# A change to a kernel

A Trainium2 kernel in Tile for eight cores. Each change is traced through the code before it is run; then its result is given, and at the end why.

## The inputs

From the reference program:

~~~python
kernel_name = 'mk_conv_seq_d2_conv_nchw128_r2_251faa'
~~~

The reference program's inputs, by name, type and shape, before any split over the cores:

~~~text
x: bfloat16 [8, 64, 64, 64]
L0_conv_k_td: bfloat16 [9, 64, 64]
L0_conv_k_dt: bfloat16 [9, 64, 64]
L0_conv_k_lr: bfloat16 [9, 64, 64]
L0_conv_k_rl: bfloat16 [9, 64, 64]
L1_conv_w_fc1: bfloat16 [16, 64]
L1_conv_ln1_w: bfloat16 [16]
L1_conv_ln1_b: bfloat16 [16]
L1_conv_w_fc2: bfloat16 [1600, 16]
L1_conv_ln2_w: bfloat16 [64]
L1_conv_ln2_b: bfloat16 [64]
L1_conv_w_expand: bfloat16 [256, 64]
L1_conv_w_shrink: bfloat16 [64, 256]
L1_conv_grn_gamma: bfloat16 [256]
L1_conv_grn_beta: bfloat16 [256]
~~~

## The kernel

This version passes the check below.

~~~python
import contextlib
from concourse import bass, mybir
from concourse.libnrt import PhysicalAddress, get_dma_mask_from_physical, logical_to_physical_core_id
from concourse.masks import make_identity
F32 = mybir.dt.float32
BF = mybir.dt.bfloat16
ALU = mybir.AluOpType
ACT = mybir.ActivationFunctionType
AX = mybir.AxisListType
CHUNKS = [(0, 256), (256, 256), (512, 512), (1024, 512), (1536, 512)]
def input_shard_spec():
    return {"x": (("core_a", "core_b", "hbm"), None, None, None)}
def route(src_rank, arm):
    base = arm.logical - arm.logical % 8
    s = logical_to_physical_core_id(base + src_rank, arm.node_id_4, trn_type="TRN2")
    d = logical_to_physical_core_id(base, arm.node_id_4, trn_type="TRN2")
    return get_dma_mask_from_physical(s, d), PhysicalAddress.from_phys(d, node_id=arm.node_id_4)
def kernel(tc, ins, outs):
    nc = tc.nc
    ins = {k: v[tuple(slice(None) for _ in v.shape)] for k, v in ins.items()}
    out = outs[0][tuple(slice(None) for _ in range(4))]
    x = ins["x"]
    xf = x.rearrange("b c h w -> (b c) (h w)")
    with tc.sbuf_pool(name="main", bufs=1) as P, contextlib.ExitStack() as scope:
        O = P.tile([128, 2048], BF, name="O")
        every = P.tile([128, 7 * 2048], BF, name="every")
        raw = P.tile([128, 4096], BF, name="raw")
        Y = P.tile([128, 64, 36], BF, name="Y")
        Z = P.tile([128, 68, 36], BF, name="Z")
        R = P.tile([128, 32, 64], BF, name="R")
        Q = P.tile([128, 2, 34, 36], BF, name="Q")
        W = {}
        kn = ["L0_conv_k_td", "L0_conv_k_dt", "L0_conv_k_lr", "L0_conv_k_rl"]
        for n in kn:
            W[n] = P.tile([128, 5, 128], BF, name="W" + n)
        def load_w(n, e0, e1):
            k = ins[n].rearrange("t i o -> i t o")
            w = W[n][:].rearrange("p d (e o) -> p (d e) o", e=2)
            e0.dma_start(out=w[0:64, 0:9, :], in_=k)
            e1.dma_start(out=w[64:128, 1:10, :], in_=k)
        def load_x(h0, h1, e0, e1):
            e0.dma_start(out=raw[64:128, h0 * 64:h1 * 64], in_=xf[:, h0 * 64:h1 * 64])
            e1.dma_start(out=raw[0:64, h0 * 64:h1 * 64 - 1], in_=xf[:, h0 * 64 + 1:h1 * 64])
        load_w(kn[0], nc.sync, nc.gpsimd)
        load_x(0, 8, nc.scalar, nc.sync)
        for n in kn:
            nc.vector.memset(W[n][0:64, 4, 64:128], 0.0)
            nc.vector.memset(W[n][64:128, 0, 0:64], 0.0)
        nc.vector.memset(Y[:, :, 0:2], 0.0)
        nc.vector.memset(Y[:, :, 34:36], 0.0)
        load_x(8, 64, nc.sync, nc.scalar)
        nc.gpsimd.memset(Z[:, 2:66, 0:2], 0.0)
        nc.gpsimd.memset(Z[:, 2:66, 34:36], 0.0)
        nc.gpsimd.memset(Z[:, 0:2, :], 0.0)
        nc.gpsimd.memset(Z[:, 66:68, :], 0.0)
        nc.gpsimd.memset(Q[:, :, 0, :], 0.0)
        nc.gpsimd.memset(Q[:, :, 33, :], 0.0)
        fc1 = P.tile([16, 128], BF, name="fc1")
        fst = P.tile([125, 13, 16], BF, name="fst")
        ln1 = P.tile([16, 2], BF, name="ln1")
        ln2 = P.tile([64, 2], BF, name="ln2")
        wex = P.tile([128, 2, 64], BF, name="wex")
        wsh = P.tile([64, 256], BF, name="wsh")
        grn = P.tile([128, 2, 2], BF, name="grn")
        load_w(kn[1], nc.sync, nc.sync)
        f2 = ins["L1_conv_w_fc2"]
        nc.sync.dma_start(out=fst[:, 0:12, :], in_=f2[0:1500].rearrange("(i p) r -> p i r", p=125))
        nc.sync.dma_start(out=fst[0:100, 12, :], in_=f2[1500:1600])
        nc.sync.dma_start(out=wex[:], in_=ins["L1_conv_w_expand"].rearrange("(g p) c -> p g c", p=128))
        nc.sync.dma_start(out=wsh[:], in_=ins["L1_conv_w_shrink"])
        for p in range(2):
            nc.sync.dma_start(out=fc1[:, 64 * p:64 * p + 64], in_=ins["L1_conv_w_fc1"])
        for i, n in enumerate(["L1_conv_ln1_w", "L1_conv_ln1_b"]):
            nc.sync.dma_start(out=ln1[:, i:i + 1], in_=ins[n].rearrange("(c a) -> c a", a=1))
        for i, n in enumerate(["L1_conv_ln2_w", "L1_conv_ln2_b"]):
            nc.sync.dma_start(out=ln2[:, i:i + 1], in_=ins[n].rearrange("(c a) -> c a", a=1))
        for i, n in enumerate(["L1_conv_grn_gamma", "L1_conv_grn_beta"]):
            nc.sync.dma_start(out=grn[:, i, :], in_=ins[n].rearrange("(g c) -> c g", g=2))
        for n in kn[2:]:
            load_w(n, nc.sync, nc.sync)
        ident = P.tile([128, 128], BF, name="ident")
        m32 = P.tile([128, 32], BF, name="m32")
        c16 = P.tile([16, 16], BF, name="c16")
        rep = P.tile([16, 128], BF, name="rep")
        selq = P.tile([128, 4], BF, name="selq")
        bmask = P.tile([128, 128], BF, name="bmask")
        b1m = P.tile([128, 128], BF, name="b1m")
        ones = P.tile([128, 128], F32, name="ones")
        mhalf = P.tile([128, 8], F32, name="mhalf")
        phalf = P.tile([128, 2], F32, name="phalf")
        f1c = P.tile([128, 128], F32, name="f1c")
        lnr = P.tile([128, 2], F32, name="lnr")
        fcr = P.tile([125, 13, 128], BF, name="fcr")
        Tp = P.tile([128, 64, 7, 7], BF, name="Tp")
        F = P.tile([128, 2, 3, 3, 128], BF, name="F")
        ln2f = P.tile([64, 1], F32, name="ln2f")
        mh = P.tile([64, 2, 128], BF, name="mh")
        weS = P.tile([64, 256], BF, name="weS")
        weT = P.tile([64, 256], BF, name="weT")
        weZ = P.tile([128, 2, 2, 256], BF, name="weZ")
        wsT = P.tile([128, 2, 128], BF, name="wsT")
        be = P.tile([128, 2], F32, name="be")
        bs = P.tile([128, 1], F32, name="bs")
        gam = P.tile([128, 2], F32, name="gam")
        warm = P.tile([128, 1], BF, name="warm")
        colsum = P.tile([128, 64], F32, name="colsum")
        psum01 = P.tile([128, 1], F32, name="psum01")
        make_identity(nc, ident[:])
        nc.gpsimd.tensor_add(m32[:], ident[:, 0:32], ident[:, 32:64])
        nc.gpsimd.tensor_add(m32[:], m32[:], ident[:, 64:96])
        nc.gpsimd.tensor_add(m32[:], m32[:], ident[:, 96:128])
        nc.gpsimd.tensor_scalar(c16[:], ident[0:16, 0:16], -1.0 / 16, 1.0 / 4096, ALU.add, ALU.mult)
        for t, v in ((selq, 0.0), (bmask, 0.0), (rep, 0.0), (ones, 1.0 / 64), (mhalf, -0.5), (phalf, 0.5), (f1c, 0.0), (fcr, 0.0), (Tp, 0.0), (F, 0.0), (weZ, 0.0)):
            nc.gpsimd.memset(t[:], v)
        for k in range(4):
            s = slice(32 * k, 32 * k + 32)
            nc.gpsimd.memset(selq[s, k:k + 1], 1.0 / 64)
            nc.gpsimd.memset(bmask[s, s], 1.0)
            nc.gpsimd.tensor_copy(rep[:, 32 * k:32 * k + 16], ident[0:16, 0:16])
        for h in range(2):
            nc.gpsimd.tensor_scalar(
                mh[:, h, :].rearrange("p (k c) -> p k c", c=32),
                ident[0:64, 32 * h:32 * h + 32].rearrange("p (k c) -> p k c", k=1).to_broadcast([64, 4, 32]), -1.0 / 64, None, ALU.add)
        def prep(PP):
            for k in range(4):
                nc.gpsimd.tensor_copy(fcr[:, 0:12, 32 * k:32 * k + 16], fst[:, 0:12, :])
                nc.gpsimd.tensor_copy(fcr[0:100, 12, 32 * k:32 * k + 16], fst[0:100, 12, :])
                yield
            t1 = PP.tile([128, 512], F32, name="t1", tag="t")
            nc.tensor.matmul(t1[:, 0:16], fc1[:], c16[:], start=True, stop=True)
            for k in range(4):
                nc.scalar.copy(f1c[:, 32 * k:32 * k + 16], t1[:, 0:16])
            yield
            t1b = PP.tile([128, 512], F32, name="t1b", tag="t")
            nc.tensor.matmul(t1b[:, 0:2], rep[:], ln1[:], start=True, stop=True)
            nc.scalar.copy(lnr[:], t1b[:, 0:2])
            yield
            nc.gpsimd.tensor_scalar(b1m[:], bmask[:], lnr[:, 1:2], None, ALU.mult)
            yield
            for k in range(4):
                tt = PP.tile([128, 512], F32, name="tt", tag="t")
                blocks = range(4 * k, min(4 * k + 4, 13))
                for j in blocks:
                    rows = 125 if j < 12 else 100
                    nc.tensor.matmul(tt[:, 125 * (j - 4 * k):125 * (j - 4 * k) + rows], fcr[0:rows, j, :], ident[0:rows, 0:rows], start=True, stop=True)
                    yield
                nch = 20 if k < 3 else 4
                nc.scalar.copy(Tp[:, 20 * k:20 * k + nch, 1:6, 1:6], tt[:, 0:25 * nch].rearrange("p (c a b) -> p c a b", a=5, b=5))
                yield
            for g in range(2):
                t2 = PP.tile([128, 512], F32, name="t2", tag="t")
                nc.tensor.matmul(t2[0:64, 0:128], wex[:, g, :], ident[:], start=True, stop=True)
                nc.scalar.copy(weT[:, 128 * g:128 * g + 128], t2[0:64, 0:128])
                yield
                t3 = PP.tile([128, 512], F32, name="t3", tag="t")
                nc.tensor.matmul(t3[:, 0:64], wsh[:, 128 * g:128 * g + 128], ident[0:64, 0:64], start=True, stop=True)
                nc.scalar.copy(wsT[:, g, 0:64], t3[:, 0:64])
                nc.scalar.copy(wsT[:, g, 64:128], t3[:, 0:64])
                yield
            nc.scalar.copy(ln2f[:], ln2[:, 0:1])
            nc.scalar.mul(weS[:], weT[:], ln2f[:])
            t4 = PP.tile([128, 512], F32, name="t4", tag="t")
            for g in range(2):
                nc.tensor.matmul(t4[:, g:g + 1], weT[:, 128 * g:128 * g + 128], ln2[:, 1:2], start=True, stop=True)
            nc.scalar.copy(be[:], t4[:, 0:2])
            nc.gpsimd.tensor_copy(gam[:], grn[:, 0, :])
            yield
            t5 = PP.tile([128, 512], F32, name="t5", tag="t")
            for g in range(2):
                nc.tensor.matmul(t5[:, 0:1], wsT[:, g, :], grn[:, 1, g:g + 1], start=(g == 0), stop=(g == 1))
            nc.scalar.copy(bs[:], t5[:, 0:1])
            yield
            for h in range(2):
                t6 = PP.tile([128, 512], F32, name="t6", tag="t")
                nc.tensor.matmul(t6[:, 0:256], mh[:, h, :], weS[:], start=True, stop=True)
                for k in range(4):
                    s = slice(32 * k, 32 * k + 32)
                    nc.scalar.copy(weZ[s, k & 1, h, :], t6[s, 0:256])
                    yield
            for k in range(4):
                ph, pw = k >> 1, k & 1
                s = slice(32 * k, 32 * k + 32)
                for dw in range(3):
                    for ow in range(2):
                        b = 2 * (dw - 1) + pw - ow + 2
                        if not 0 <= b <= 4:
                            continue
                        for h in range(2):
                            eng = nc.gpsimd.tensor_copy if h else nc.scalar.copy
                            for oh in range(2):
                                a = 2 * (0 - 1) + ph - oh + 2
                                eng(F[s, h, dw, :, 64 * oh + 32 * ow:64 * oh + 32 * ow + 32],
                                    Tp[s, 32 * h:32 * h + 32, a + 1:a + 6:2, b + 1].rearrange("p c d -> p d c"))
                        yield
            nc.scalar.activation(warm[:], be[:, 0:1], ACT.Gelu)
            yield
        hsq = P.tile([128, 1], F32, name="hsq")
        hv = P.tile([128, 1], F32, name="hv")
        hr = P.tile([128, 1], F32, name="hr")
        h1 = P.tile([128, 1], F32, name="h1")
        L0 = P.tile([128, 128], F32, name="L0")
        L = P.tile([128, 128], BF, name="L")
        wc = P.tile([128, 2, 3, 3, 128], BF, name="wc")
        G = P.tile([128, 2, 64, 64], BF, name="G")
        ss = P.tile([128, 2, 10], F32, name="ss")
        with tc.psum_pool(name="pv", bufs=1) as PV:
            hp = PV.tile([128, 16], F32, name="hp", tag="v")
            wps = PV.tile([128, 512], F32, name="wps", tag="rp")
            with tc.psum_pool(name="pscan", bufs=4) as PS, tc.psum_pool(name="pprep", bufs=2) as PP, tc.sbuf_pool(name="kscan", bufs=2) as KS:
                def keep(n, prev, reps=12):
                    nc.tensor.matmul(wps[:, 0:32 * reps], W[n][:, 2, :], prev[:, 2:34].rearrange("p (a m) -> p a m", a=1).to_broadcast([128, reps, 32]), start=True, stop=True)
                def junk(dep):
                    nc.tensor.matmul(wps[:], W[kn[3]][:, 2, :], Z[:, 2:18, 2:34], start=True, stop=True)
                def step(n, prev, new, cur, rev, acc=None):
                    ps = PS.tile([128, 32], F32, name="ps")
                    order = list(range(5))
                    if rev:
                        order = order[::-1]
                    for i, d in enumerate(order):
                        nc.tensor.matmul(ps[:], W[n][:, d, :], prev[:, d:d + 32], start=(i == 0), stop=(i == 4))
                    keep(n, prev)
                    kw = {} if acc is None else {"accum_out": acc}
                    nc.vector.scalar_tensor_tensor(out=new, in0=ps[:], scalar=0.0, in1=cur, op0=ALU.max, op1=ALU.add, **kw)
                def rawrow(h):
                    return raw[:, h * 64:h * 64 + 64:2]
                todo = prep(PP)
                nc.vector.tensor_copy(Y[:, 0, 2:34], rawrow(0))
                k = 0
                for h in range(1, 64):
                    step(kn[0], Y[:, h - 1, :], Y[:, h, 2:34], rawrow(h), k & 1)
                    k += 1
                    if h >= 36:
                        next(todo, None)
                def rephase(h):
                    q, m = h & 1, h >> 1
                    for pw in range(2):
                        dst = Z[64 * (1 - q):64 * (1 - q) + 64, 2 + pw:66:2, 2 + m]
                        src = Y[64 * (1 - pw):64 * (1 - pw) + 64, h, 2:34]
                        if pw == q:
                            nc.scalar.copy(dst, src)
                        else:
                            nc.gpsimd.tensor_copy(dst, src)
                rephase(63)
                for h in range(62, -1, -1):
                    step(kn[1], Y[:, h + 1, :], Y[:, h, 2:34], Y[:, h, 2:34], k & 1)
                    k += 1
                    rephase(h)
                cc = scope.enter_context(tc.collective(replica_groups=[list(range(8))], shared_outs=[every[:]], sems=len(CHUNKS)))
                for w in range(1, 64):
                    step(kn[2], Z[:, 1 + w, :], Z[:, 2 + w, 2:34], Z[:, 2 + w, 2:34], k & 1)
                    k += 1
                    next(todo, None)
                for _ in todo:
                    pass
                Rv = R[:].rearrange("p (m e) w -> p e m w", e=2)
                def column(w):
                    if w >= 2:
                        j = KS.tile([128, 32], BF, name="j")
                        nc.scalar.activation(j[:], Z[:, 2 + w, 2:34], ACT.Copy, accum_out=colsum[:, w:w + 1])
                    for b in range(2):
                        for q in range(2):
                            hf = 1 - q
                            dst = Rv[64 * b:64 * b + 64, q, :, w]
                            src = Z[64 * hf:64 * hf + 64, 2 + w, 2 + 16 * b:18 + 16 * b]
                            if b == hf:
                                nc.scalar.copy(dst, src)
                            else:
                                nc.gpsimd.tensor_copy(dst, src)
                column(63)
                for w in range(62, -1, -1):
                    step(kn[3], Z[:, 3 + w, :], Z[:, 2 + w, 2:34], Z[:, 2 + w, 2:34], k & 1, colsum[:, w:w + 1] if w < 2 else None)
                    k += 1
                    if w == 1:
                        nc.vector.tensor_reduce(out=psum01[:], in_=colsum[:, 1:64], axis=AX.X, op=ALU.add)
                    if w >= 1:
                        column(w)
                    if w % 16 == 0:
                        for kb in range(4):
                            ph, pw = kb >> 1, kb & 1
                            for h in range(2):
                                s0 = 64 * (1 - ph) + 32 * h
                                nc.sync.dma_start(out=Q[32 * kb:32 * kb + 32, h, 1 + w // 2:9 + w // 2, :], in_=Z[s0:s0 + 32, 2 + w + pw:18 + w:2, :])
                column(0)
                for i, c in enumerate((psum01[:], colsum[:, 0:1])):
                    nc.tensor.matmul(hp[:, 0:1], f1c[:], c, start=(i == 0), stop=(i == 1))
                nc.scalar.activation(hsq[:], hp[:, 0:1], ACT.Square)
                nc.vector.tensor_scalar(h1[:], hp[:, 0:1], lnr[:, 0:1], None, ALU.mult)
                nc.vector.tensor_scalar(L0[:], bmask[:], h1[:], None, ALU.mult)
                nc.tensor.matmul(hp[:, 8:9], ones[:], hsq[:], start=True, stop=True)
                for i in range(6):
                    junk(hsq)
                nc.vector.tensor_scalar(hv[:], hp[:, 8:9], 1e-6, None, ALU.add)
                nc.gpsimd.tensor_tensor(hr[:], hv[:], mhalf[:, 0:1], ALU.pow)
                nc.vector.scalar_tensor_tensor(out=L[:], in0=L0[:], scalar=hr[:], in1=b1m[:], op0=ALU.mult, op1=ALU.add)
            with tc.psum_pool(name="pz", bufs=2) as PZ, tc.psum_pool(name="pe", bufs=2) as PE_, tc.sbuf_pool(name="wk", bufs=2) as K:
                mb = m32[:].rearrange("p (k c) -> p k c", k=1).to_broadcast([128, 12, 32])
                for h in range(2):
                    for dw in range(3):
                        i = 3 * h + dw
                        if i % 2 == 0:
                            kp = PE_.tile([128, 2, 512], F32, name="kp", tag="e")
                        nc.tensor.matmul(kp[:, i % 2, 0:384], L[:], F[:, h, dw].rearrange("p a b -> p (a b)"), start=True, stop=True)
                        nc.vector.tensor_mul(
                            wc[:, h, dw].rearrange("p a (k c) -> p (a k) c", c=32),
                            kp[:, i % 2, 0:384].rearrange("p (k c) -> p k c", c=32), mb)
                def conv(q, nw):
                    n = 32 * nw
                    z = PZ.tile([128, 2, 256], F32, name="z")
                    for h in range(2):
                        i = 0
                        for dw in range(3):
                            for dh in range(3):
                                nc.tensor.matmul(z[:, h, 0:n].rearrange("p (w m) -> p w m", m=32), wc[:, h, dw, dh, :],
                                                 Q[:, h, q + dw:q + dw + nw, 1 + dh:33 + dh], start=(i == 0), stop=(i == 8))
                                i += 1
                    sq = K.tile([128, 2, 256], BF, name="sq")
                    zc = K.tile([128, 2, 256], BF, name="zc")
                    nc.scalar.copy(zc[:, :, 0:n], z[:, :, 0:n])
                    nc.vector.tensor_mul(sq[:, :, 0:n], zc[:, :, 0:n], zc[:, :, 0:n])
                    nb = n // 128
                    v = PV.tile([128, 2, 8], F32, name="v", tag="v")
                    for i, t in ((1, zc), (0, sq)):
                        for b in range(nb):
                            for h in range(2):
                                nc.tensor.matmul(v[:, i, 4 * b:4 * b + 4], t[:, h, 128 * b:128 * b + 128], selq[:], start=(h == 0), stop=(h == 1))
                    u2 = K.tile([128, 8], F32, name="u2")
                    nc.scalar.activation(u2[:, 0:4 * nb], v[:, 1, 0:4 * nb], ACT.Square)
                    ve = K.tile([128, 8], F32, name="ve")
                    nc.vector.scalar_tensor_tensor(out=ve[:, 0:4 * nb], in0=v[:, 0, 0:4 * nb], scalar=1e-6, in1=u2[:, 0:4 * nb], op0=ALU.add, op1=ALU.subtract)
                    rs = K.tile([128, 8], BF, name="rs")
                    nc.vector.tensor_scalar(ve[:, 0:4 * nb], ve[:, 0:4 * nb], 1e-6, None, ALU.max)
                    nc.gpsimd.tensor_tensor(rs[:, 0:4 * nb], ve[:, 0:4 * nb], mhalf[:, 0:4 * nb], ALU.pow)
                    return q, nw, zc, rs
                def rest(q, nw, zc, rs, k, last):
                    n = 32 * nw
                    rp = PV.tile([128, 256], F32, name="rp", tag="rp")
                    for b in range(n // 128):
                        for j in range(4):
                            nc.tensor.matmul(rp[32 * j:32 * j + 32, 128 * b:128 * b + 128], rs[:, 4 * b + j:4 * b + j + 1].to_broadcast([128, 32]), ident[:], start=True, stop=True)
                    zn = K.tile([128, 2, 256], BF, name="zn")
                    nc.vector.tensor_mul(zn[:, :, 0:n], rp[:, 0:n].rearrange("p (h f) -> p h f", h=1).to_broadcast([128, 2, n]), zc[:, :, 0:n])
                    for g in range(2):
                        e = PE_.tile([128, 2, 512], F32, name="e", tag="e")
                        ev = e[:, :, 0:2 * n].rearrange("p h (m w e) -> p h e w m", e=2, w=nw)
                        for pw in range(2):
                            for h in range(2):
                                for ph in range(2):
                                    s = slice(64 * ph, 64 * ph + 64)
                                    nc.tensor.matmul(ev[:, ph, pw], weZ[s, pw, h, 128 * g:128 * g + 128], zn[s, h, 0:n], start=(h == 0), stop=(h == 1))
                        ws = slice(2 * q, 2 * q + 2 * nw)
                        gv = G[:, g, :, ws].rearrange("p (m e) w -> p e m w", e=2)
                        nc.scalar.activation(gv, e[:, :, 0:2 * n].rearrange("p e (m w) -> p e m w", w=2 * nw), ACT.Gelu, bias=be[:, g:g + 1])
                        jk = K.tile([128, 64, 16], BF, name="jk")
                        hs = 64 if g == 0 else 32
                        gw = G[:, g, 0:hs, ws]
                        nc.vector.tensor_tensor_reduce(out=jk[:, 0:hs, 0:2 * nw], in0=gw, in1=gw, scale=1.0, scalar=0.0, op0=ALU.mult, op1=ALU.add, accum_out=ss[:, g, k:k + 1])
                        if hs == 32:
                            nc.scalar.activation(jk[:, hs:64, 0:2 * nw], G[:, g, hs:64, ws], ACT.Square, accum_out=ss[:, g, 5 + k:6 + k])
                nc.gpsimd.memset(ss[:, 0, 5:10], 0.0)
                parts = [(28, 4), (20, 8), (12, 8), (4, 8), (0, 4)]
                pend = None
                for k, (q, nw) in enumerate(parts):
                    cur = conv(q, nw)
                    if pend is not None:
                        rest(*pend, k - 1, False)
                    pend = cur
                rest(*pend, 4, True)
                s2 = P.tile([128, 2], F32, name="s2")
                gx = P.tile([128, 2], F32, name="gx")
                gg = P.tile([128, 2], F32, name="gg")
                mn = P.tile([128, 1], F32, name="mn")
                rn = P.tile([128, 1], F32, name="rn")
                sc = P.tile([128, 2], F32, name="sc")
                wf = P.tile([128, 2, 64], BF, name="wf")
                nc.vector.tensor_reduce(out=s2[:], in_=ss[:], axis=AX.X, op=ALU.add)
                nc.gpsimd.tensor_tensor(gx[:], s2[:], phalf[:, 0:2], ALU.pow)
                nc.vector.tensor_add(mn[:], gx[:, 0:1], gx[:, 1:2])
                nc.vector.tensor_mul(gg[:], gx[:], gam[:])
                mp = PV.tile([128, 1], F32, name="mp", tag="v")
                nc.tensor.matmul(mp[:], ones[:], mn[:], start=True, stop=True)
                nc.vector.tensor_scalar(rn[:], mp[:], 0.25, 1e-6, ALU.mult, ALU.add)
                nc.vector.reciprocal(rn[:], rn[:])
                nc.vector.tensor_scalar(sc[:], gg[:], rn[:], 1.0, ALU.mult, ALU.add)
                for g in range(2):
                    nc.vector.tensor_scalar(wf[:, g, :], wsT[:, g, 0:64], sc[:, g:g + 1], None, ALU.mult)
        Gf = G[:].rearrange("p g h w -> p g (h w)")
        Rf = R[:].rearrange("p h w -> p (h w)")
        with tc.psum_pool(name="po", bufs=4) as PO:
            for j, (s0, n) in enumerate(CHUNKS):
                o = PO.tile([128, 512], F32, name="o")
                for b in range(2):
                    for g in range(2):
                        f0 = 2048 * b + s0
                        nc.tensor.matmul(o[64 * b:64 * b + 64, 0:n], wf[:, g, :], Gf[:, g, f0:f0 + n], start=(g == 0), stop=(g == 1))
                nc.vector.scalar_tensor_tensor(out=O[:, s0:s0 + n], in0=o[:, 0:n], scalar=bs[:], in1=Rf[:, s0:s0 + n], op0=ALU.add, op1=ALU.add)
        of = out.rearrange("r c h w -> r c (h w)")
        for arm in tc.SwitchCoreId([mybir.EngineType.Pool, mybir.EngineType.SP]):
            rank = arm.logical % 8
            if rank:
                mask, pa = route(rank, arm)
                for j, (s0, n) in enumerate(CHUNKS):
                    e0 = 7 * s0 + (rank - 1) * n
                    cc.remote_dma(every[:, e0:e0 + n], O[:, s0:s0 + n], remote_sem=cc.sems[j], pid=pa.pnc, routing_id=pa.rid, dma_engine_mask=mask)
            else:
                cc.wait_entry_barrier(synchronizes=[])
                inc = sum(bin(route(r, arm)[0]).count("1") for r in range(1, 8))
                for j, (s0, n) in enumerate(CHUNKS):
                    cc.wait_inc(cc.sems[j], inc, acquire=[every[:, 7 * s0:7 * (s0 + n)]])
                def own(j):
                    s0, n = CHUNKS[j]
                    for b in range(2):
                        nc.sync.dma_start(out=of[0, :, 2048 * b + s0:2048 * b + s0 + n], in_=O[64 * b:64 * b + 64, s0:s0 + n])
                def others(j):
                    s0, n = CHUNKS[j]
                    for b in range(2):
                        nc.sync.dma_start(
                            out=of[1:8, :, 2048 * b + s0:2048 * b + s0 + n].rearrange("r c f -> c r f"),
                            in_=every[64 * b:64 * b + 64, 7 * s0:7 * (s0 + n)].rearrange("p (r f) -> p r f", r=7))
                own(0)
                own(1)
                others(0)
                others(1)
                own(2)
                others(2)
                own(3)
                others(3)
                own(4)
                others(4)
~~~

## The check

Each version is built for the chip and then run in the instruction-level simulator with its race detector on. The run must end, and the outputs must be finite and agree with the reference within bounds. A version can fail by a data race, a semaphore race, a deadlock, NaN or inf, wrong values, a read of memory that it has not written, or a refusal by the build. The simulator fills memory that was never written with NaN and refuses most reads of bytes that still belong to an earlier tile. Tile gives a tile its slot at its first write; tiles of one tag take their slots in the order in which the code first writes them, while other ready work may be reordered; a deadlock over slots is found when the kernel is built.

## Change 1, to the kernel above

~~~diff
--- before.py
+++ after.py
@@ -103,6 +103,8 @@
         bs = P.tile([128, 1], F32, name="bs")
         gam = P.tile([128, 2], F32, name="gam")
         warm = P.tile([128, 1], BF, name="warm")
+        eps = P.tile([128, 1], F32, name="eps")
+        nc.gpsimd.memset(eps[:], 1e-6)
         colsum = P.tile([128, 64], F32, name="colsum")
         psum01 = P.tile([128, 1], F32, name="psum01")
         make_identity(nc, ident[:])
@@ -192,7 +194,7 @@
                                 eng(F[s, h, dw, :, 64 * oh + 32 * ow:64 * oh + 32 * ow + 32],
                                     Tp[s, 32 * h:32 * h + 32, a + 1:a + 6:2, b + 1].rearrange("p c d -> p d c"))
                         yield
-            nc.scalar.activation(warm[:], be[:, 0:1], ACT.Gelu)
+            nc.scalar.activation(warm[:], ones[:, 0:1], ACT.Sqrt)
             yield
         hsq = P.tile([128, 1], F32, name="hsq")
         hv = P.tile([128, 1], F32, name="hv")
@@ -206,11 +208,11 @@
         with tc.psum_pool(name="pv", bufs=1) as PV:
             hp = PV.tile([128, 16], F32, name="hp", tag="v")
             wps = PV.tile([128, 512], F32, name="wps", tag="rp")
+            def junk():
+                nc.tensor.matmul(wps[:], W[kn[3]][:, 2, :], Z[:, 2:18, 2:34], start=True, stop=True)
             with tc.psum_pool(name="pscan", bufs=4) as PS, tc.psum_pool(name="pprep", bufs=2) as PP, tc.sbuf_pool(name="kscan", bufs=2) as KS:
                 def keep(n, prev, reps=12):
                     nc.tensor.matmul(wps[:, 0:32 * reps], W[n][:, 2, :], prev[:, 2:34].rearrange("p (a m) -> p a m", a=1).to_broadcast([128, reps, 32]), start=True, stop=True)
-                def junk(dep):
-                    nc.tensor.matmul(wps[:], W[kn[3]][:, 2, :], Z[:, 2:18, 2:34], start=True, stop=True)
                 def step(n, prev, new, cur, rev, acc=None):
                     ps = PS.tile([128, 32], F32, name="ps")
                     order = list(range(5))
@@ -280,109 +282,218 @@
                             for h in range(2):
                                 s0 = 64 * (1 - ph) + 32 * h
                                 nc.sync.dma_start(out=Q[32 * kb:32 * kb + 32, h, 1 + w // 2:9 + w // 2, :], in_=Z[s0:s0 + 32, 2 + w + pw:18 + w:2, :])
-                column(0)
-                for i, c in enumerate((psum01[:], colsum[:, 0:1])):
-                    nc.tensor.matmul(hp[:, 0:1], f1c[:], c, start=(i == 0), stop=(i == 1))
-                nc.scalar.activation(hsq[:], hp[:, 0:1], ACT.Square)
-                nc.vector.tensor_scalar(h1[:], hp[:, 0:1], lnr[:, 0:1], None, ALU.mult)
-                nc.vector.tensor_scalar(L0[:], bmask[:], h1[:], None, ALU.mult)
-                nc.tensor.matmul(hp[:, 8:9], ones[:], hsq[:], start=True, stop=True)
-                for i in range(6):
-                    junk(hsq)
-                nc.vector.tensor_scalar(hv[:], hp[:, 8:9], 1e-6, None, ALU.add)
-                nc.gpsimd.tensor_tensor(hr[:], hv[:], mhalf[:, 0:1], ALU.pow)
-                nc.vector.scalar_tensor_tensor(out=L[:], in0=L0[:], scalar=hr[:], in1=b1m[:], op0=ALU.mult, op1=ALU.add)
-            with tc.psum_pool(name="pz", bufs=2) as PZ, tc.psum_pool(name="pe", bufs=2) as PE_, tc.sbuf_pool(name="wk", bufs=2) as K:
-                mb = m32[:].rearrange("p (k c) -> p k c", k=1).to_broadcast([128, 12, 32])
-                for h in range(2):
+                pass
+            ms = scope.enter_context(contextlib.ExitStack())
+            ms.enter_context(tc.manual_schedule(engines={mybir.EngineType.PE, mybir.EngineType.Activation, mybir.EngineType.DVE, mybir.EngineType.Pool}))
+            for i, c in enumerate((psum01[:], colsum[:, 0:1])):
+                nc.tensor.matmul(hp[:, 0:1], f1c[:], c, start=(i == 0), stop=(i == 1))
+            for i in range(2):
+                junk()
+            nc.scalar.activation(hsq[:], hp[:, 0:1], ACT.Square)
+            nc.vector.tensor_scalar(h1[:], hp[:, 0:1], lnr[:, 0:1], None, ALU.mult)
+            nc.vector.tensor_scalar(L0[:], bmask[:], h1[:], None, ALU.mult)
+            nc.tensor.matmul(hp[:, 8:9], ones[:], hsq[:], start=True, stop=True)
+            for i in range(4):
+                junk()
+            nc.scalar.activation(hv[:], hp[:, 8:9], ACT.Sqrt, bias=eps[:])
+            nc.scalar.activation(warm[:], be[:, 0:1], ACT.Gelu)
+            column(0)
+            nc.vector.reciprocal(hr[:], hv[:])
+            nc.vector.scalar_tensor_tensor(out=L[:], in0=L0[:], scalar=hr[:], in1=b1m[:], op0=ALU.mult, op1=ALU.add)
+            with tc.psum_pool(name="pz", bufs=2) as PZ, tc.psum_pool(name="pe", bufs=2) as PE_, tc.sbuf_pool(name="wk", bufs=3) as K:
+                parts = [(28, 4), (20, 8), (12, 8), (4, 8), (0, 4)]
+                T = [{} for _ in parts]
+                def A(k, h):
+                    q, nw = parts[k]
+                    n = 32 * nw
+                    t = T[k]
+                    if h == 0:
+                        t["z"] = PZ.tile([128, 2, 256], F32, name="z")
+                    i = 0
                     for dw in range(3):
-                        i = 3 * h + dw
-                        if i % 2 == 0:
-                            kp = PE_.tile([128, 2, 512], F32, name="kp", tag="e")
-                        nc.tensor.matmul(kp[:, i % 2, 0:384], L[:], F[:, h, dw].rearrange("p a b -> p (a b)"), start=True, stop=True)
-                        nc.vector.tensor_mul(
-                            wc[:, h, dw].rearrange("p a (k c) -> p (a k) c", c=32),
-                            kp[:, i % 2, 0:384].rearrange("p (k c) -> p k c", c=32), mb)
-                def conv(q, nw):
-                    n = 32 * nw
-                    z = PZ.tile([128, 2, 256], F32, name="z")
-                    for h in range(2):
-                        i = 0
-                        for dw in range(3):
-                            for dh in range(3):
-                                nc.tensor.matmul(z[:, h, 0:n].rearrange("p (w m) -> p w m", m=32), wc[:, h, dw, dh, :],
-                                                 Q[:, h, q + dw:q + dw + nw, 1 + dh:33 + dh], start=(i == 0), stop=(i == 8))
-                                i += 1
-                    sq = K.tile([128, 2, 256], BF, name="sq")
-                    zc = K.tile([128, 2, 256], BF, name="zc")
-                    nc.scalar.copy(zc[:, :, 0:n], z[:, :, 0:n])
-                    nc.vector.tensor_mul(sq[:, :, 0:n], zc[:, :, 0:n], zc[:, :, 0:n])
-                    nb = n // 128
+                        for dh in range(3):
+                            nc.tensor.matmul(t["z"][:, h, 0:n].rearrange("p (w m) -> p w m", m=32), wc[:, h, dw, dh, :],
+                                             Q[:, h, q + dw:q + dw + nw, 1 + dh:33 + dh], start=(i == 0), stop=(i == 8))
+                            i += 1
+                def Bz(k):
+                    n = 32 * parts[k][1]
+                    t = T[k]
+                    t["zc"] = K.tile([128, 2, 256], BF, name="zc")
+                    nc.scalar.copy(t["zc"][:, :, 0:n], t["z"][:, :, 0:n])
+                def Bs(k):
+                    n = 32 * parts[k][1]
+                    t = T[k]
+                    t["sq"] = K.tile([128, 2, 256], BF, name="sq")
+                    zc = t["zc"][:, :, 0:n]
+                    nc.vector.tensor_mul(t["sq"][:, :, 0:n], zc, zc)
+                def C(k):
+                    t = T[k]
+                    nb = parts[k][1] // 4
                     v = PV.tile([128, 2, 8], F32, name="v", tag="v")
-                    for i, t in ((1, zc), (0, sq)):
+                    for i, d in ((1, t["zc"]), (0, t["sq"])):
                         for b in range(nb):
                             for h in range(2):
-                                nc.tensor.matmul(v[:, i, 4 * b:4 * b + 4], t[:, h, 128 * b:128 * b + 128], selq[:], start=(h == 0), stop=(h == 1))
+                                nc.tensor.matmul(v[:, i, 4 * b:4 * b + 4], d[:, h, 128 * b:128 * b + 128], selq[:], start=(h == 0), stop=(h == 1))
                     u2 = K.tile([128, 8], F32, name="u2")
                     nc.scalar.activation(u2[:, 0:4 * nb], v[:, 1, 0:4 * nb], ACT.Square)
                     ve = K.tile([128, 8], F32, name="ve")
                     nc.vector.scalar_tensor_tensor(out=ve[:, 0:4 * nb], in0=v[:, 0, 0:4 * nb], scalar=1e-6, in1=u2[:, 0:4 * nb], op0=ALU.add, op1=ALU.subtract)
-                    rs = K.tile([128, 8], BF, name="rs")
                     nc.vector.tensor_scalar(ve[:, 0:4 * nb], ve[:, 0:4 * nb], 1e-6, None, ALU.max)
-                    nc.gpsimd.tensor_tensor(rs[:, 0:4 * nb], ve[:, 0:4 * nb], mhalf[:, 0:4 * nb], ALU.pow)
-                    return q, nw, zc, rs
-                def rest(q, nw, zc, rs, k, last):
-                    n = 32 * nw
+                    t["rs"] = K.tile([128, 8], BF, name="rs")
+                    nc.gpsimd.tensor_tensor(t["rs"][:, 0:4 * nb], ve[:, 0:4 * nb], mhalf[:, 0:4 * nb], ALU.pow)
+                def D(k):
+                    t = T[k]
+                    n = 32 * parts[k][1]
+                    rs = t["rs"]
                     rp = PV.tile([128, 256], F32, name="rp", tag="rp")
                     for b in range(n // 128):
                         for j in range(4):
                             nc.tensor.matmul(rp[32 * j:32 * j + 32, 128 * b:128 * b + 128], rs[:, 4 * b + j:4 * b + j + 1].to_broadcast([128, 32]), ident[:], start=True, stop=True)
-                    zn = K.tile([128, 2, 256], BF, name="zn")
-                    nc.vector.tensor_mul(zn[:, :, 0:n], rp[:, 0:n].rearrange("p (h f) -> p h f", h=1).to_broadcast([128, 2, n]), zc[:, :, 0:n])
-                    for g in range(2):
-                        e = PE_.tile([128, 2, 512], F32, name="e", tag="e")
-                        ev = e[:, :, 0:2 * n].rearrange("p h (m w e) -> p h e w m", e=2, w=nw)
-                        for pw in range(2):
-                            for h in range(2):
-                                for ph in range(2):
-                                    s = slice(64 * ph, 64 * ph + 64)
-                                    nc.tensor.matmul(ev[:, ph, pw], weZ[s, pw, h, 128 * g:128 * g + 128], zn[s, h, 0:n], start=(h == 0), stop=(h == 1))
-                        ws = slice(2 * q, 2 * q + 2 * nw)
-                        gv = G[:, g, :, ws].rearrange("p (m e) w -> p e m w", e=2)
-                        nc.scalar.activation(gv, e[:, :, 0:2 * n].rearrange("p e (m w) -> p e m w", w=2 * nw), ACT.Gelu, bias=be[:, g:g + 1])
-                        jk = K.tile([128, 64, 16], BF, name="jk")
-                        hs = 64 if g == 0 else 32
-                        gw = G[:, g, 0:hs, ws]
-                        nc.vector.tensor_tensor_reduce(out=jk[:, 0:hs, 0:2 * nw], in0=gw, in1=gw, scale=1.0, scalar=0.0, op0=ALU.mult, op1=ALU.add, accum_out=ss[:, g, k:k + 1])
-                        if hs == 32:
-                            nc.scalar.activation(jk[:, hs:64, 0:2 * nw], G[:, g, hs:64, ws], ACT.Square, accum_out=ss[:, g, 5 + k:6 + k])
+                    t["zn"] = K.tile([128, 2, 256], BF, name="zn")
+                    nc.vector.tensor_mul(t["zn"][:, :, 0:n], rp[:, 0:n].rearrange("p (h f) -> p h f", h=1).to_broadcast([128, 2, n]), t["zc"][:, :, 0:n])
+                def E(k, g):
+                    t = T[k]
+                    nw = parts[k][1]
+                    n = 32 * nw
+                    t[g] = PE_.tile([128, 2, 512], F32, name="e", tag="e")
+                    ev = t[g][:, :, 0:2 * n].rearrange("p h (m w e) -> p h e w m", e=2, w=nw)
+                    for pw in range(2):
+                        for h in range(2):
+                            for ph in range(2):
+                                s = slice(64 * ph, 64 * ph + 64)
+                                nc.tensor.matmul(ev[:, ph, pw], weZ[s, pw, h, 128 * g:128 * g + 128], t["zn"][s, h, 0:n], start=(h == 0), stop=(h == 1))
+                def ws(k):
+                    q, nw = parts[k]
+                    return slice(2 * q, 2 * q + 2 * nw)
+                def GE(k, g):
+                    nw = parts[k][1]
+                    gv = G[:, g, :, ws(k)].rearrange("p (m e) w -> p e m w", e=2)
+                    nc.scalar.activation(gv, T[k][g][:, :, 0:64 * nw].rearrange("p e (m w) -> p e m w", w=2 * nw), ACT.Gelu, bias=be[:, g:g + 1])
+                def S(k, g, part=None):
+                    n = 2 * parts[k][1]
+                    jk = K.tile([128, 64, 16], BF, name="jk")
+                    hs = {None: slice(0, 64), 0: slice(0, 32), 1: slice(32, 64)}[part]
+                    gw = G[:, g, hs, ws(k)]
+                    if part == 1:
+                        nc.scalar.activation(jk[:, hs, 0:n], gw, ACT.Square, accum_out=ss[:, g, 5 + k:6 + k])
+                    else:
+                        nc.vector.tensor_tensor_reduce(out=jk[:, hs, 0:n], in0=gw, in1=gw, scale=1.0, scalar=0.0, op0=ALU.mult, op1=ALU.add, accum_out=ss[:, g, k:k + 1])
+                kc = K.tile([128, 6, 384], BF, name="kc")
+                kps = [None] * 6
+                def kp(i):
+                    if i % 2 == 0:
+                        kps[i] = kps[i + 1] = PE_.tile([128, 2, 512], F32, name="kp", tag="e")
+                    nc.tensor.matmul(kps[i][:, i % 2, 0:384], L[:], F[:, i // 3, i % 3].rearrange("p a b -> p (a b)"), start=True, stop=True)
+                def mask(i, eng, src):
+                    eng.tensor_mul(wc[:, i // 3, i % 3].rearrange("p a (k c) -> p (a k) c", c=32),
+                                   src.rearrange("p (k c) -> p k c", c=32),
+                                   m32[:].rearrange("p (k c) -> p k c", k=1).to_broadcast([128, 12, 32]))
+                def direct(i):
+                    mask(i, nc.vector, kps[i][:, i % 2, 0:384])
+                def staged(i, eng):
+                    nc.scalar.copy(kc[:, i, :], kps[i][:, i % 2, 0:384])
+                    mask(i, eng, kc[:, i, :])
                 nc.gpsimd.memset(ss[:, 0, 5:10], 0.0)
-                parts = [(28, 4), (20, 8), (12, 8), (4, 8), (0, 4)]
-                pend = None
-                for k, (q, nw) in enumerate(parts):
-                    cur = conv(q, nw)
-                    if pend is not None:
-                        rest(*pend, k - 1, False)
-                    pend = cur
-                rest(*pend, 4, True)
+                for i in range(4):
+                    kp(i)
+                direct(0)
+                staged(1, nc.vector)
+                kp(4)
+                kp(5)
+                staged(4, nc.gpsimd)
+                direct(2)
+                staged(3, nc.vector)
+                staged(5, nc.vector)
+                A(0, 0)
+                A(0, 1)
+                Bz(0)
+                Bs(0)
+                A(1, 0)
+                C(0)
+                A(1, 1)
+                Bz(1)
+                Bs(1)
+                D(0)
+                A(2, 0)
+                C(1)
+                E(0, 0)
+                E(0, 1)
+                GE(0, 0)
+                GE(0, 1)
+                A(2, 1)
+                Bz(2)
+                Bs(2)
+                S(0, 0)
+                S(0, 1, 0)
+                S(0, 1, 1)
+                A(3, 0)
+                D(1)
+                C(2)
+                A(3, 1)
+                Bz(3)
+                Bs(3)
+                E(1, 0)
+                E(1, 1)
+                GE(1, 0)
+                C(3)
+                GE(1, 1)
+                A(4, 0)
+                D(2)
+                A(4, 1)
+                S(1, 1, 1)
+                Bz(4)
+                E(2, 0)
+                E(2, 1)
+                GE(2, 0)
+                S(1, 0)
+                Bs(4)
+                D(3)
+                C(4)
+                GE(2, 1)
+                S(1, 1, 0)
+                S(2, 0)
+                E(3, 0)
+                E(3, 1)
+                GE(3, 0)
+                GE(3, 1)
+                D(4)
+                S(2, 1, 0)
+                E(4, 0)
+                E(4, 1)
+                GE(4, 0)
+                GE(4, 1)
+                S(2, 1, 1)
+                S(3, 1, 1)
+                S(4, 1, 1)
+                S(3, 0)
+                S(3, 1, 0)
+                S(4, 0)
+                S(4, 1, 0)
                 s2 = P.tile([128, 2], F32, name="s2")
                 gx = P.tile([128, 2], F32, name="gx")
                 gg = P.tile([128, 2], F32, name="gg")
                 mn = P.tile([128, 1], F32, name="mn")
                 rn = P.tile([128, 1], F32, name="rn")
-                sc = P.tile([128, 2], F32, name="sc")
+                wg = P.tile([128, 2, 64], F32, name="wg")
                 wf = P.tile([128, 2, 64], BF, name="wf")
+                hps = PV.tile([128, 512], F32, name="hps", tag="rp")
+                def hot(k):
+                    for i in range(k):
+                        nc.tensor.matmul(hps[:], W[kn[3]][:, 2, :], G[:, 1, 0:64, 0:8], start=True, stop=True)
+                hot(4)
                 nc.vector.tensor_reduce(out=s2[:], in_=ss[:], axis=AX.X, op=ALU.add)
                 nc.gpsimd.tensor_tensor(gx[:], s2[:], phalf[:, 0:2], ALU.pow)
                 nc.vector.tensor_add(mn[:], gx[:, 0:1], gx[:, 1:2])
-                nc.vector.tensor_mul(gg[:], gx[:], gam[:])
                 mp = PV.tile([128, 1], F32, name="mp", tag="v")
                 nc.tensor.matmul(mp[:], ones[:], mn[:], start=True, stop=True)
+                hot(3)
+                nc.vector.tensor_mul(gg[:], gx[:], gam[:])
+                for g in range(2):
+                    nc.vector.tensor_scalar(wg[:, g, :], wsT[:, g, 0:64], gg[:, g:g + 1], None, ALU.mult)
                 nc.vector.tensor_scalar(rn[:], mp[:], 0.25, 1e-6, ALU.mult, ALU.add)
                 nc.vector.reciprocal(rn[:], rn[:])
-                nc.vector.tensor_scalar(sc[:], gg[:], rn[:], 1.0, ALU.mult, ALU.add)
-                for g in range(2):
-                    nc.vector.tensor_scalar(wf[:, g, :], wsT[:, g, 0:64], sc[:, g:g + 1], None, ALU.mult)
+                nc.vector.scalar_tensor_tensor(out=wf[:], in0=wg[:], scalar=rn[:], in1=wsT[:, :, 0:64], op0=ALU.mult, op1=ALU.add)
+                ms.close()
         Gf = G[:].rearrange("p g h w -> p g (h w)")
         Rf = R[:].rearrange("p h w -> p (h w)")
         with tc.psum_pool(name="po", bufs=4) as PO:
~~~

### Trace

1. The hunks, in order.
 - Constants: a new `eps` [128,1] F32, set by a Pool memset to 1e-6.
 - End of `prep`: `warm` now gets `Sqrt` of `ones[:, 0:1]` instead of `Gelu` of `be`.
 - `junk` moves out of the scan pools, still writing `wps` (tag "rp").
 - `column(0)` and the `hp` chain move after the scan pools close, inside `tc.manual_schedule` for PE, Activation, DVE and Pool. `hr` comes from `Sqrt` plus `reciprocal`.
 - `conv`/`rest` become `A, Bz, Bs, C, D, E, GE, S`, called in a hand-written order; pool "wk" goes from 2 to 3 bufs.
 - The kernel masks go through `kps` (tag "e") and a new `kc` [128,6,384] BF.
 - Tail: `hps` (tag "rp"), `wg`, and a one-instruction `wf`.

2. `eps` and `warm`. `nc.gpsimd.memset(eps[:], 1e-6)` writes all 128 rows long before `bias=eps[:]` reads them. `ones` is memset to 1/64 before `prep` runs, so its square root is 0.125. The later `Gelu` reads `be`, written in `prep` by `nc.scalar.copy(be[:], t4[:, 0:2])`, and `for _ in todo: pass` drains the generator before the fourth scan. These accesses are ordered by Tile's tracked dependencies.

3. Does `column(0)` use a closed pool? `j = KS.tile(...)` sits under `if w >= 2`, so w=0 only copies `Z[..., 2, ...]` into `Rv`. No KS tile is requested. `junk` needs only `wps`, `W` and `Z`, all in outer pools. `colsum[:, 0:1]` comes from the last `step` through `acc`, not from `column(0)`, so moving that call behind the `hp` matmuls removes no producer.

4. Head arithmetic. The old form was `hv = mean + 1e-6`, `hr = hv^-0.5`. The new form is `hv = Sqrt(hp + eps)`, `hr = 1/hv`, the same value. The Trainium skill's ScalarE page states the function as func(scale·in + bias) and measures Sqrt error at tens of ULP, negligible beside the BF16 `L`. ACT may read PSUM. The value is equivalent.

5. PSUM space. "pv" holds two banks. "pz" has 2 × 2048 B = two banks; "pe" has 2 × 4096 B = four banks. The total is eight, unchanged. `hps` at 2048 B equals `wps` in its tag. SBUF growth is about 13.8 KB for `kc`, plus a third buffer for tiles of at most 2 KB, and the main tiles come to about 110 KB; this is far below the limit.

6. Can the fixed engine order deadlock over tag "e"? With two slots, `kps[0]` takes slot 0 and `kps[2]` slot 1. `kp(4)` needs slot 0, whose readers `direct(0)` and the ACT copy in `staged(1)` are issued before it. `E(0,0)` needs `kps[2]`, read by `direct(2)` and `staged(3)` earlier. `E(0,1)` needs `kps[4]`, read by `staged(4)` and `staged(5)` earlier. `E(1,0)`/`E(1,1)` need `GE(0,0)`/`GE(0,1)`, both earlier. `E(2,0)`/`E(2,1)` follow `GE(1,0)`/`GE(1,1)`. `E(3,1)` needs `GE(2,1)`, which stands after `C(4)` and before `E(3,0)`. `E(4,*)` follow `GE(3,*)`. Every release precedes its claimant.

7. Tag "z", two slots. `A(2,0)` needs `Bz(0)`, `A(3,0)` needs `Bz(1)`, `A(4,0)` needs `Bz(2)`; all are earlier in the list. Tag "v", one slot: `C(0)` needs the `hp` readers `hsq`, `h1` and `hv`, earlier; each later `C` needs the u2 and ve reads inside the previous one; `mp` follows `C(4)`. Tag "rp": `D(0)` follows the last `junk`; each `D` needs the previous `zn` multiply; `hps` follows `D(4)`.

8. The "wk" tags, three slots. `Bz(3)` reuses zc of part 0, last read by `D(0)`, already listed; `Bz(4)` reuses part 1, last read by `D(1)`, listed before `A(3,1)`. `Bs(3)` and `Bs(4)` need `C(0)` and `C(1)`. `rs` in `C(3)` needs `D(0)`, in `C(4)` needs `D(1)`. `zn` in `D(3)` needs `E(0,*)`, in `D(4)` needs `E(1,*)`. `jk` is write-only. The list is thus a topological order for slots as well as data, so a cycle among PE, ACT, DVE and Pool does not arise.

9. Does every read find its producer? For part 0: `A, Bz, Bs, C, D, E, GE, S`. For part 2: `A(2,0)`, `A(2,1)`, `Bz(2)`, `Bs(2)`, `C(2)`, `D(2)`, `E(2,0)`, `E(2,1)`, `GE(2,0)`, `GE(2,1)`, with `S(2,0)` after `GE(2,0)` and `S(2,1,*)` after `GE(2,1)`. For part 4: `Bz(4)` follows `A(4,1)`, `C(4)` follows `Bs(4)`, `D(4)` precedes `E(4,0)`. `S(1,1,1)` follows `GE(1,1)`. All six masks (0,1,4,2,3,5) precede `A(0,0)`, so all of `wc` is written.

10. Coverage of `ss`. `S(k,0)` fills `ss[:,0,k]`, `S(k,1,0)` fills `ss[:,1,k]`, `S(k,1,1)` fills `ss[:,1,5+k]`; each appears for k=0..4. The memset fills `ss[:,0,5:10]`. All 20 columns are written once before the reduce. Finding: complete.

11. Mask operands. `staged(4, nc.gpsimd)` reads `kc` and `m32` from SBUF, not PSUM; the PSUM read is on ACT. Rounding to BF16 before a 0/1 mask gives the same BF16 as after it. `kc` rows 0 and 2 are never written and never read.

12. PSUM hazards. In `z`, the h=0 group closes before `A(k,1)` starts in that bank, so a start flag clears no open sum. In `E` the two row halves go to banks `ph`=0 and 1, and pw=0 closes before pw=1 opens, so row tiles do not share a bank. In `v`, ACT and DVE both read one bank; the Trainium skill's PSUM page calls this a collision if simultaneous, but Tile serialises same-bank pairs within a tensor. Nothing printed says `manual_schedule` drops Tile's semaphores.

13. Tail. Old: `wsT*(gg*rn+1)`. New: `wg = wsT*gg`, `wf = wg*rn + wsT`, equal, with shapes [128,2,64] throughout and fp32 scalars. `hot` reads `G[:, 1, 0:64, 0:8]`, written by `GE(4,1)`, 512 columns into one bank. `def mask` is rebound by `mask, pa = route(...)` only after its last call. `ms.close()` ends the region before the output stage.

14. Weighing. The riskiest new access is the slot reuse by `E(3,1)` under a fixed order, closed by `GE(2,1)` standing before `E(3,0)`. No fault was met; what remains is the unprinted behaviour of `manual_schedule`. The forecast is a pass.

Verdict before the run: it passes the check (chance of passing: 83 in 100).

### Result

The version passed the check.

## Why change 1 passed

A near version deadlocked:

~~~text
concourse.bass_interp.DeadlockException: Deadlock detected!
Tile rp_3067 (needed by I-3068, InstMatmult from kernel.py::353) is waiting for a slot of tag 'rp' (without tag= or offset=, a tile's tag is its name) of pool 'pv' (bufs=1); all of that tag's slots are held by wps_230.
If the tiles on a line above must be live at the same time, raise bufs= for their tag or give some of them another tag.
Core 0, ins I-3069, InstMatmult from kernel.py::353 deadlocked waiting for instruction I-3068, InstMatmult from kernel.py::353 to start in instruction I-3069
[cut]
~~~

From that version to this one:

~~~diff
--- before.py
+++ after.py
@@ -211,6 +211,4 @@
             def junk():
                 nc.tensor.matmul(wps[:], W[kn[3]][:, 2, :], Z[:, 2:18, 2:34], start=True, stop=True)
-            def hot(i):
-                nc.tensor.matmul(wps[:], W[kn[3]][:, 2, :], G[:, 1, 0:64, 0:8], start=True, stop=True)
             with tc.psum_pool(name="pscan", bufs=4) as PS, tc.psum_pool(name="pprep", bufs=2) as PP, tc.sbuf_pool(name="kscan", bufs=2) as KS:
                 def keep(n, prev, reps=12):
@@ -479,6 +477,9 @@
                 wg = P.tile([128, 2, 64], F32, name="wg")
                 wf = P.tile([128, 2, 64], BF, name="wf")
-                for i in range(4):
-                    hot(i)
+                hps = PV.tile([128, 512], F32, name="hps", tag="rp")
+                def hot(k):
+                    for i in range(k):
+                        nc.tensor.matmul(hps[:], W[kn[3]][:, 2, :], G[:, 1, 0:64, 0:8], start=True, stop=True)
+                hot(4)
                 nc.vector.tensor_reduce(out=s2[:], in_=ss[:], axis=AX.X, op=ALU.add)
                 nc.gpsimd.tensor_tensor(gx[:], s2[:], phalf[:, 0:2], ALU.pow)
@@ -486,6 +487,5 @@
                 mp = PV.tile([128, 1], F32, name="mp", tag="v")
                 nc.tensor.matmul(mp[:], ones[:], mn[:], start=True, stop=True)
-                for i in range(3):
-                    hot(i)
+                hot(3)
                 nc.vector.tensor_mul(gg[:], gx[:], gam[:])
                 for g in range(2):
~~~

The easiest place to break was the one-slot tag "rp" of pool "pv" (`bufs=1`). It serves `wps`, then the `rp` tile of each `D(k)`, then the warm-up matmuls at the tail. Tile hands the slot on only after the last access of the tile that holds it; that rule comes from the message and Tile's release model.

In this version the last write to `wps` is the head's `junk()`, before `D(0)`. The tail takes a new tile, `hps = PV.tile([128, 512], F32, name="hps", tag="rp")`, and both `hot(4)` and `hot(3)` write that. So `wps` is released before `D(0)` asks, each `rp` after its `zn` multiply, and `hps` comes last.

The near version's `hot` wrote `wps[:]` after all the `D` calls. The message says the `rp` tile was waiting while "all of that tag's slots are held by wps_230". `wps` could not be released until the tail matmuls ran. Those read `G[:, 1, 0:64, 0:8]`, which `GE(4, 1)` fills from results that need `D(4)`. The wait therefore closed on itself.

The other tags hold by list order: for example `GE(2, 1)` stands before `E(3, 1)`, which takes its "e" slot.

On a chip. No chip run of this version is shown, and a pass in the simulator leaves that open.

The trace in hindsight. The forecast was right. Step 7 decided it: "`D(0)` follows the last `junk`", and `hps` follows `D(4)`.

Step 8's "`jk` is write-only" is true, since no line reads `jk`; a reused `jk` slot still waits for the write that held it, which stands earlier in the list. Step 9's check of "every read" spelled out parts 0, 2 and 4, and of parts 1 and 3 it named only `S(1,1,1)`; the printed list has all calls for those too. 

Step 12 rested on a guess, that `manual_schedule` keeps Tile's semaphores; the pass shows that no race was detected in this kernel. The slot doubts of steps 6 to 8 are settled for the build.

To carry over: when a tag with one slot serves several tiles in turn, check that no tile is accessed again after a later tile of that tag is first written; for a late use such as a warm-up matmul, take a tile of its own, first written at that point, or raise `bufs=` for the tag or give some of the tiles another tag.
